# A change to a kernel

A Trainium2 kernel in Tile for eight cores. Each change is traced through the code before it is run; then its result is given, and at the end why.

## The inputs

From the reference program:

~~~python
kernel_name = 'mk_xattn_ffn_d1_seqx_r4_bf0003'
~~~

The reference program's inputs, by name, type and shape, before any split over the cores:

~~~text
x: bfloat16 [32, 112, 256]
ctx_768: bfloat16 [32, 375, 192]
L0_xattn_Wq: bfloat16 [256, 512]
L0_xattn_Wk: bfloat16 [192, 512]
L0_xattn_Wv: bfloat16 [192, 512]
L0_xattn_Wout: bfloat16 [512, 256]
L0_xattn_bout: bfloat16 [256]
L0_ffn_Wr: bfloat16 [256, 8]
L0_ffn_rb: bfloat16 [8]
L0_ffn_W1: bfloat16 [8, 256, 512]
L0_ffn_W2: bfloat16 [8, 512, 256]
L0_ffn_W3: bfloat16 [8, 256, 512]
L0_ffn_Ws1: bfloat16 [256, 512]
L0_ffn_Ws2: bfloat16 [512, 256]
L0_ffn_Ws3: bfloat16 [256, 512]
~~~

## The kernel

This version passes the check below.

~~~python
import concourse.bass as bass
import concourse.tile as tile
from concourse import mybir
from concourse import replica_groups as rg
from concourse import dve_ops
from concourse.masks import make_identity, make_upper_triangular
BF = mybir.dt.bfloat16
F32 = mybir.dt.float32
HF = mybir.dt.float16
ACT = mybir.ActivationFunctionType
ALU = mybir.AluOpType
AX = mybir.AxisListType
NB, T, D, S, C, H, DH = 4, 112, 256, 375, 192, 8, 64
J = 125
TOK = NB * T
E, HID = 8, 512
HT = 2 * T
BIG = 3.0e38
NMIN = 32
ETS = mybir.EngineType
GENG = [ETS.PE, ETS.Activation, ETS.DVE, ETS.Pool]
SHARD = ("core_a", "core_b", "hbm")
def input_shard_spec():
    return {"x": (SHARD, None, None), "ctx_768": (SHARD, None, None)}
def kernel(tc, ins, outs):
    nc = tc.nc
    x_in, ctx_in = ins["x"], ins["ctx_768"]
    out = outs[0]
    with tc.sbuf_pool(name="const", bufs=1) as cp, tc.sbuf_pool(name="work", bufs=3) as wp:
        x = cp.tile([T, NB, D], BF, name="x")
        ctx = cp.tile([J, NB, 3, C], BF, name="ctx")
        wq = cp.tile([128, 2, 512], BF, name="wq")
        wk = cp.tile([128, 512], BF, name="wk")
        wk2 = cp.tile([128, 512], BF, name="wk2")
        wv = cp.tile([128, 512], BF, name="wv")
        wv2 = cp.tile([128, 512], BF, name="wv2")
        wo = cp.tile([128, 4, D], BF, name="wo")
        cr = ctx_in[:, :, :].rearrange("b (p r) c -> p b r c", r=3)
        nc.sync.dma_start(out=ctx[:, 0:1], in_=cr[:, 0:1])
        xr = x_in[:, :, :].rearrange("b t d -> t b d")
        nc.scalar.dma_start(out=x[:, 0:2], in_=xr[:, 0:2])
        nc.sync.dma_start(out=wk[:], in_=ins["L0_xattn_Wk"][0:128, :])
        nc.scalar.dma_start(out=wk2[0:64], in_=ins["L0_xattn_Wk"][128:C, :])
        nc.sync.dma_start(out=wv[:], in_=ins["L0_xattn_Wv"][0:128, :])
        nc.sync.dma_start(out=wv2[0:64], in_=ins["L0_xattn_Wv"][128:C, :])
        nc.scalar.dma_start(out=wq[:], in_=ins["L0_xattn_Wq"][:, :].rearrange("(k p) n -> p k n", p=128))
        nc.sync.dma_start(out=ctx[:, 1:2], in_=cr[:, 1:2])
        nc.scalar.dma_start(out=x[:, 2:4], in_=xr[:, 2:4])
        nc.sync.dma_start(out=ctx[:, 2:4], in_=cr[:, 2:4])
        bout = cp.tile([T, D], BF, name="bout")
        rb = cp.tile([T, E], BF, name="rb")
        wr = cp.tile([128, 2, E], BF, name="wr")
        nc.sync.dma_start(out=bout[:], in_=ins["L0_xattn_bout"][:].unsqueeze(0).to_broadcast([T, D]))
        nc.sync.dma_start(out=rb[:], in_=ins["L0_ffn_rb"][:].unsqueeze(0).to_broadcast([T, E]))
        nc.sync.dma_start(out=wr[:], in_=ins["L0_ffn_Wr"][:, :].rearrange("(k p) n -> p k n", p=128))
        nc.sync.dma_start(out=wo[:], in_=ins["L0_xattn_Wout"][:, :].rearrange("(k p) n -> p k n", p=128))
        ident = cp.tile([128, 128], BF, name="ident")
        w1 = cp.tile([128, 9, 2, HID], BF, name="w1")
        w3 = cp.tile([128, 9, 2, HID], BF, name="w3")
        w2 = cp.tile([128, 9, 4, D], BF, name="w2")
        nc.sync.dma_start(out=w1[:, 8], in_=ins["L0_ffn_Ws1"][:, :].rearrange("(k p) n -> p k n", p=128))
        nc.sync.dma_start(out=w3[:, 8], in_=ins["L0_ffn_Ws3"][:, :].rearrange("(k p) n -> p k n", p=128))
        nc.sync.dma_start(out=w2[:, 8], in_=ins["L0_ffn_Ws2"][:, :].rearrange("(k p) n -> p k n", p=128))
        for e in range(E):
            nc.sync.dma_start(out=w1[:, e], in_=ins["L0_ffn_W1"][e, :, :].rearrange("(k p) n -> p k n", p=128))
            nc.sync.dma_start(out=w3[:, e], in_=ins["L0_ffn_W3"][e, :, :].rearrange("(k p) n -> p k n", p=128))
            nc.sync.dma_start(out=w2[:, e], in_=ins["L0_ffn_W2"][e, :, :].rearrange("(k p) n -> p k n", p=128))
        idh = cp.tile([128, 128], HF, name="idh")
        mhalf = cp.tile([T, NB], F32, name="mhalf")
        qT = cp.tile([128, 4, TOK], HF, name="qT")
        kT = cp.tile([128, 4, NB, S], HF, name="kT")
        v = cp.tile([J, NB, 3, H, DH + 1], HF, name="v")
        ctxT = cp.tile([128, NB, 2, 3, J], BF, name="ctxT")
        xb = cp.tile([T, NB, D], F32, name="xb")
        oT = cp.tile([128, NB, 4, T], HF, name="oT")
        x1 = cp.tile([T, NB, D], F32, name="x1")
        xnT = cp.tile([128, 2, TOK], HF, name="xnT")
        x2T = cp.tile([128, 2, TOK], HF, name="x2T")
        mv = cp.tile([T, 2, NB, 2], F32, name="mv")
        rz = cp.tile([T, NB, 2, 4], F32, name="rz")
        rs = cp.tile([T, 2, NB], F32, name="rs")
        def ln_stats(src, i, b):
            st = wp.tile([T, 6], F32, name="bnst")
            nc.vector.bn_stats(out=st[:], in_=src)
            nc.vector.bn_aggr(out=mv[:, i, b, :], in_=st[:])
        def ln_rstd(i, lo, hi):
            nc.vector.tensor_scalar(out=rs[:, i, lo:hi], in0=mv[:, i, lo:hi, 1], scalar1=1e-5, scalar2=None, op0=ALU.add)
            nc.gpsimd.tensor_tensor(out=rs[:, i, lo:hi], in0=rs[:, i, lo:hi], in1=mhalf[:, 0:hi - lo], op=ALU.pow)
        def ln_apply(dst, src, i, b):
            nc.vector.tensor_scalar(out=dst, in0=src, scalar1=mv[:, i, b, 0:1], scalar2=rs[:, i, b:b + 1], op0=ALU.subtract, op1=ALU.mult)
        xn = cp.tile([T, NB, D], HF, name="xn")
        x2 = cp.tile([128, NB, D], HF, name="x2")
        yT = [cp.tile([128, 2, 704], BF, name=f"yT{i}") for i in range(2)]
        mine = cp.tile([T, NB, D], BF, name="mine")
        every = cp.tile([T, NB, 8, D], BF, name="every")
        orr = out[:, :, :].rearrange("(r b) t d -> t b r d", r=8)
        zz = cp.tile([128, 512], BF, name="zz")
        lt = cp.tile([T, T], BF, name="lt")
        ones = cp.tile([T, 128], BF, name="ones")
        iota1 = cp.tile([128, 256], BF, name="iota1")
        iota8 = cp.tile([T, E], F32, name="iota8")
        slots = cp.tile([T, 2 * HT], HF, name="slots")
        exs = [cp.tile([J, 3, 2, 4, 128], BF, name=f"ex{i}") for i in range(2)]
        class Half:
            pass
        ybuf = [cp.tile([128, 2, 256], BF, name=f"ye{i}") for i in range(5)]
        hs = []
        for i in range(2):
            q = Half()
            q.i, q.b0, q.t0 = i, 2 * i, i * HT
            q.rkm = cp.tile([128, 2, E], F32, name=f"rkm{i}")
            q.ns, q.offv = {}, {}
            q.sp = [nc.tensor.shape_register(i * E + e) for e in range(E)]
            q.sa = [nc.scalar.shape_register(i * E + e) for e in range(E)]
            q.sv = [nc.vector.shape_register(i * E + e) for e in range(E)]
            q.sw = [nc.vector.shape_register(16 + i * E + e) for e in range(E)]
            hs.append(q)
        A, B = hs
        with tc.psum_pool(name="ps", bufs=4) as pp:
            def consts():
                for t in exs:
                    nc.gpsimd.memset(t[:, :, :, :, T:128], 0.0)
                nc.gpsimd.memset(v[:, :, :, :, DH:DH + 1], 1.0)
                nc.gpsimd.tensor_tensor(out=xb[:], in0=x[:], in1=bout[:].unsqueeze(1).to_broadcast([T, NB, D]), op=ALU.add)
                nc.gpsimd.memset(x2[96:128], 0.0)
                nc.gpsimd.memset(ones[:], 1.0)
                make_upper_triangular(nc, lt[:], val=1.0, diag=False)
                nc.gpsimd.iota(iota1[:], pattern=[[1, 256]], base=1, channel_multiplier=0, allow_small_or_imprecise_dtypes=True)
                nc.gpsimd.iota(iota8[:], pattern=[[1, E]], base=0, channel_multiplier=0, allow_small_or_imprecise_dtypes=True)
                nc.gpsimd.iota(slots[:], pattern=[[1, 2 * HT]], base=0, channel_multiplier=0, allow_small_or_imprecise_dtypes=True)
                for q in hs:
                    nc.gpsimd.memset(q.rkm[:], 0.0)
                for t in ybuf:
                    nc.gpsimd.memset(t[:], 0.0)
            def load_ctx(b, eng="v"):
                pt = pp.tile([128, 2, 3, 128], BF, name="mm")
                for r in range(3):
                    nc.tensor.transpose(pt[:, 0, r, 0:J], ctx[:, b, r, 0:128], ident[:J, :J])
                for r in range(3):
                    nc.tensor.transpose(pt[:, 1, r, 0:J], ctxd(b)[:, r], ident[:J, :J])
                evac(eng, ctxT[:, b], pt[:, :, :, 0:J])
            def evac(eng, out, in_):
                (nc.scalar.copy if eng == "a" else nc.vector.tensor_copy)(out=out, in_=in_)
            def ctxd(b):
                return yT[b % 2][0:J, 0, 0:384].rearrange("p (r c) -> p r c", r=3)
            def dup_ctx(b, eng):
                eng.tensor_copy(out=ctxd(b).rearrange("p r (g c) -> p r g c", g=2), in_=ctx[:, b, :, 128:C].unsqueeze(2).to_broadcast([J, 3, 2, 64]))
            def kbanks(b):
                banks[b, 0] = [pp.tile([128, S], F32, name="mm") for _ in range(4)]
            def vbanks(b, tag="mm"):
                if tag == "mm":
                    banks[b, 1] = [pp.tile([J, 512], F32, name="mm") for _ in range(3)]
                else:
                    vtiles[:] = [pp.tile([J, 2, 512], F32, name="s", bufs=2) for _ in range(2)]
                    banks[b, 1] = [t[:, g] for t in vtiles for g in range(2)]
            def k128(b, m, eng=None):
                first = eng is None
                nc.tensor.matmul(banks[b, 0][m][:, 0:S], wk[:, m * 128:(m + 1) * 128], ctxT[:, b, 0].rearrange("p r j -> p (r j)"), start=first, stop=not first)
                if eng:
                    evac(eng, kT[:, m, b, :], banks[b, 0][m][:, 0:S])
            def k64(b, engs=None):
                first = engs is None
                for i in range(2):
                    for g in range(2):
                        m, gs = 2 * i + g, slice(g * 64, (g + 1) * 64)
                        nc.tensor.matmul(banks[b, 0][m][:, 0:S], wk2[gs, m * 128:(m + 1) * 128], ctxT[gs, b, 1].rearrange("p r j -> p (r j)"), start=first, stop=not first)
                    for m in (2 * i, 2 * i + 1):
                        if engs:
                            evac(engs[m], kT[:, m, b, :], banks[b, 0][m][:, 0:S])
            def vpart(b, i):
                return (2, (i - 2) * 256, 256) if b == 0 and i > 1 else (i, 0, 512)
            def vevac(b, i, eng):
                r, c0, n = vpart(b, i)
                evac(eng, v[:, b, r, c0 // DH:(c0 + n) // DH, 0:DH], banks[b, 1][i][:, 0:n].rearrange("p (h d) -> p h d", d=DH))
            def v128(b, i, eng=None):
                r, c0, n = vpart(b, i)
                first = eng is None
                nc.tensor.matmul(banks[b, 1][i][:, 0:n], ctxT[:, b, 0, r, :], wv[:, c0:c0 + n], start=first, stop=not first)
                if eng:
                    vevac(b, i, eng)
            def v64(b, first=True):
                for i in range(len(banks[b, 1])):
                    r, c0, n = vpart(b, i)
                    gs = slice((i % 2) * 64, (i % 2) * 64 + 64)
                    nc.tensor.matmul(banks[b, 1][i][:, 0:n], ctxT[gs, b, 1, r, :], wv2[gs, c0:c0 + n], start=first, stop=not first)
            def qtrans(h):
                pt = pp.tile([128, 2, HT], HF, name="mm")
                for b in range(2):
                    for k in range(2):
                        nc.tensor.transpose(pt[:, k, b * T:(b + 1) * T], xn[:, 2 * h + b, k * 128:(k + 1) * 128], idh[:T, :T])
                nc.vector.tensor_copy(out=xnT[:, :, h * HT:(h + 1) * HT], in_=pt[:])
            def qproj(h, m, eng):
                hs_ = slice(h * HT, (h + 1) * HT)
                pq = pp.tile([128, HT], F32, name="mm")
                for k in range(2):
                    nc.tensor.matmul(pq[:], wq[:, k, m * 128:(m + 1) * 128], xnT[:, k, hs_], start=k == 0, stop=k == 1)
                (nc.scalar.copy if eng == "a" else nc.vector.tensor_copy)(out=qT[:, m, hs_], in_=pq[:])
            def scores(b, r):
                ex = exs[b % 2]
                if 1:
                    s = pp.tile([J, 2, 512], F32, name="s", bufs=2)
                    for m in range(4):
                        for g in range(2):
                            nc.tensor.matmul(s[:, g, m * T:(m + 1) * T], kT[g * 64:(g + 1) * 64, m, b, r * J:(r + 1) * J],
                                             qT[g * 64:(g + 1) * 64, m, b * T:(b + 1) * T], start=True, stop=True)
                    nc.scalar.activation(out=ex[:, r, :, :, 0:T], in_=s[:, :, 0:4 * T].rearrange("p g (m t) -> p g m t", m=4), func=ACT.Exp, scale=0.125)
            def av(b):
                ex = exs[b % 2]
                pos_[b] = []
                for g in range(2):
                    po = pp.tile([128, 4, 128], F32, name="mm")
                    for m in range(4):
                        for r in range(3):
                            nc.tensor.matmul(po[:, m, 0:DH + 1], ex[:, r, g, m, :], v[:, b, r, 2 * m + g, :], start=r == 0, stop=r == 2)
                    pos_[b].append(po)
            def norm(b):
                o = wp.tile([T, 4, 2, DH], HF, name="o", bufs=2)
                for g, po in enumerate(pos_[b]):
                    nc.vector.reciprocal(out=rz[:, b, g], in_=po[0:T, :, DH])
                for g, po in enumerate(pos_[b]):
                    nc.vector.tensor_tensor(out=o[:, :, g], in0=po[0:T, :, 0:DH], in1=rz[:, b, g].unsqueeze(2).to_broadcast([T, 4, DH]), op=ALU.mult)
                os_[b] = o
            def otrans(b, eng="v"):
                pt = pp.tile([128, 4, T], HF, name="mm")
                for m in range(4):
                    nc.tensor.transpose(pt[:, m, :], os_[b][:, m].rearrange("p g d -> p (g d)"), idh[:T, :T])
                (nc.scalar.copy if eng == "a" else nc.vector.tensor_copy)(out=oT[:, b], in_=pt[:])
            os_, pos_, banks, vtiles = {}, {}, {}, []
            def oproj(b):
                px = pp.tile([T, D], F32, name="mm")
                for m in range(4):
                    nc.tensor.matmul(px[:], oT[:, b, m, :], wo[:, m, :], start=m == 0, stop=m == 3)
                nc.vector.tensor_tensor(out=x1[:, b, :], in0=px[:], in1=xb[:, b, :], op=ALU.add)
            def stats2(b, fill=iter(())):
                st = wp.tile([T, 6], F32, name="bnst")
                nc.vector.bn_stats(out=st[:], in_=x1[:, b, :])
                next(fill, None)
                nc.vector.bn_aggr(out=mv[:, 1, b, :], in_=st[:])
                next(fill, None)
                ln_rstd(1, b, b + 1)
                for _ in fill:
                    pass
            def ln2(b):
                ln_apply(x2[0:T, b, :], x1[:, b, :], 1, b)
            def x2t(b, eng="v"):
                pt = pp.tile([128, 2, T], HF, name="mm")
                for k in range(2):
                    nc.tensor.transpose(pt[:, k, :], x2[0:T, b, k * 128:(k + 1) * 128], idh[:T, :T])
                (nc.scalar.copy if eng == "a" else nc.vector.tensor_copy)(out=x2T[:, :, b * T:(b + 1) * T], in_=pt[:])
            def ptile(shape, dt=F32):
                return pp.tile(shape, dt, name="mm")
            def safe1(q):
                z = rz[:, q.b0:q.b0 + 2].rearrange("p b g m -> p (b g m)")
                q.cok = wp.tile([T, 2, 16], BF, name="cok", bufs=1)
                nc.gpsimd.tensor_scalar(out=q.cok[:, 0], in0=z, scalar1=1e-30, scalar2=None, op0=ALU.is_ge)
                nc.gpsimd.tensor_scalar(out=q.cok[:, 1], in0=z, scalar1=1e20, scalar2=None, op0=ALU.is_le)
            def safe2(q):
                pc = ptile([1, 32])
                nc.tensor.matmul(pc[:], ones[:, 0:1], q.cok[:].rearrange("p k z -> p (k z)"), start=True, stop=True)
                q.cnt = wp.tile([1, 1], mybir.dt.int32, name="cnt")
                with nc.allow_low_precision(reason="a count up to 3584"):
                    nc.vector.tensor_reduce(out=q.cnt[:], in_=pc[:], axis=AX.X, op=ALU.add)
            def guard(q):
                _, vals = nc.values_load_multi_w_load_instructions(q.cnt[:], engines=GENG, min_val=0, max_val=32 * T,
                                                                   skip_runtime_bounds_check_because="a sum of 32 x 112 zeros and ones")
                with tc.If(vals[0] < 32 * T, preferred_fallthrough_block=False):
                    for b in (q.b0, q.b0 + 1):
                        exact(b)
                    if q.i:
                        w = wp.tile([1, 1], F32, name="f")
                        nc.scalar.activation(out=w[:], in_=x1[0:1, 0, 0:1], func=ACT.Silu)
            def exact(b):
                p, pn = (mine[:, 2 * i:2 * i + 2, :].rearrange("p b d -> p (b d)")[:, 0:S] for i in range(2))
                pT = yT[1][0:J, 0, 0:3 * T].rearrange("p (r t) -> p r t", r=3)
                of = yT[1][:, 1, 0:4 * T].rearrange("p (m t) -> p m t", m=4)
                for m in range(4):
                    for g in range(2):
                        gs = slice(g * 64, (g + 1) * 64)
                        ps = ptile([T, S])
                        nc.tensor.matmul(ps[:], qT[gs, m, b * T:(b + 1) * T], kT[gs, m, b, :], start=True, stop=True)
                        f = wp.tile([T, 4], F32, name="f")
                        nc.vector.tensor_reduce(out=f[:, 0:1], in_=ps[:], axis=AX.X, op=ALU.max)
                        nc.vector.tensor_scalar(out=f[:, 1:2], in0=f[:, 0:1], scalar1=-0.125, scalar2=None, op0=ALU.mult)
                        nc.scalar.activation(out=p, in_=ps[:], func=ACT.Exp, bias=f[:, 1:2], scale=0.125, accum_out=f[:, 2:3])
                        nc.vector.reciprocal(out=f[:, 3:4], in_=f[:, 2:3])
                        nc.vector.tensor_scalar(out=pn, in0=p, scalar1=f[:, 3:4], scalar2=None, op0=ALU.mult)
                        pt = ptile([J, 3, T], BF)
                        for r in range(3):
                            nc.tensor.transpose(pt[:, r], pn[:, r * J:(r + 1) * J], ident[:T, :T])
                        nc.scalar.copy(out=pT, in_=pt[:])
                        po = ptile([64, T])
                        for r in range(3):
                            nc.tensor.matmul(po[:], v[:, b, r, 2 * m + g, 0:DH], pT[:, r], start=r == 0, stop=r == 2)
                        nc.scalar.copy(out=of[gs, m], in_=po[:])
                px = ptile([T, D])
                for m in range(4):
                    nc.tensor.matmul(px[:], of[:, m], wo[:, m, :], start=m == 0, stop=m == 3)
                nc.vector.tensor_tensor(out=x1[:, b, :], in0=px[:], in1=xb[:, b, :], op=ALU.add)
                stats2(b)
                ln2(b)
                x2t(b)
            def route1(q):
                q.pl = ptile([T, 2, E])
                for b in range(2):
                    for k in range(2):
                        nc.tensor.matmul(q.pl[:, b, :], x2T[:, k, q.t0 + b * T:q.t0 + (b + 1) * T], wr[:, k, :], start=k == 0, stop=k == 1)
                sel = wp.tile([T, 2, E], F32, name="sel")
                lg = wp.tile([T, 2, E], F32, name="lg", bufs=1)
                yield
                nc.vector.scalar_tensor_tensor(out=sel[:], in0=q.pl[:], scalar=0.0625, in1=rb[:].unsqueeze(1).to_broadcast([T, 2, E]), op0=ALU.mult, op1=ALU.add)
                yield
                nc.scalar.copy(out=lg[:], in_=q.pl[:])
                mx = wp.tile([T, 2, 8], F32, name="mx")
                ix = wp.tile([T, 2, 8], mybir.dt.uint32, name="ix")
                yield
                for b in range(2):
                    nc.vector.max(out=mx[:, b], in_=sel[:, b])
                yield
                for b in range(2):
                    nc.vector.max_index(out=ix[:, b], in_max=mx[:, b], in_values=sel[:, b])
                yield
                idx = wp.tile([T, 2, 2], F32, name="idx")
                nc.vector.tensor_copy(out=idx[:].rearrange("p k b -> p b k"), in_=ix[:, :, 0:2])
                yield
                G = wp.tile([T, 2, 4, E], BF, name="G")
                q.G = G
                i8 = iota8[:].unsqueeze(1).to_broadcast([T, 4, E])
                ib = idx[:].rearrange("p k b -> p (k b)").unsqueeze(2).to_broadcast([T, 4, E])
                nc.vector.tensor_tensor(out=G[:, 0], in0=i8, in1=ib, op=ALU.is_equal)
                nc.vector.tensor_tensor(out=G[:, 1], in0=i8, in1=ib, op=ALU.is_gt)
                yield
                q.M = wp.tile([T, 2, 2, E], BF, name="M")
                nc.vector.tensor_tensor(out=q.M[:], in0=G[:, :, 0:2], in1=G[:, :, 2:4], op=ALU.add)
                df = wp.tile([T, 2, E], F32, name="df")
                t2 = wp.tile([T, 2, E], F32, name="t2")
                dl = q.dl = wp.tile([T, 2], F32, name="dl")
                nc.vector.tensor_tensor(out=df[:], in0=G[:, 0, 0:2], in1=G[:, 0, 2:4], op=ALU.subtract)
                yield
                nc.vector.tensor_tensor(out=t2[:], in0=df[:], in1=lg[:], op=ALU.mult)
                yield
                nc.vector.tensor_reduce(out=dl[:], in_=t2[:], axis=AX.X, op=ALU.add)
            def route2(q):
                M = q.M
                rk = ptile([128, 4, 2 * E])
                q.rk = rk
                cn = rk[:, 2, :].rearrange("p (s e) -> p s e", s=2)
                for b in range(2):
                    nc.tensor.matmul(cn, ones[:], M[:, :, b, :], start=b == 0, stop=b == 1)
                nc.tensor.matmul(rk[0:T, 0, 0:E], lt[:], M[:, 0, 0, :], start=True, stop=True)
                nc.tensor.matmul(rk[0:T, 0, E:2 * E], lt[:], M[:, 0, 1, :], start=True, stop=False)
                nc.tensor.matmul(rk[0:T, 0, E:2 * E], ones[:, 0:T], M[:, 0, 0, :], start=False, stop=True)
                yield
                ci = wp.tile([1, 2, E], mybir.dt.int32, name="ci")
                nc.vector.tensor_scalar(out=ci[:, 0], in0=rk[0:1, 2, 0:E], scalar1=float(NMIN), scalar2=None, op0=ALU.max)
                nc.vector.tensor_copy(out=ci[:, 1], in_=rk[0:1, 2, E:2 * E])
                q.ci = ci
                yield
                nc.vector.scalar_tensor_tensor(out=q.rkm[0:T], in0=rk[0:T, 0, :].rearrange("p (b e) -> p b e", b=2), scalar=1.0, in1=M[:, 0], op0=ALU.add, op1=ALU.mult)
                q.pos = wp.tile([T, 2, E], F32, name="pos")
                offc = wp.tile([T, E], F32, name="offc")
                nc.vector.tensor_copy(out=offc[:], in_=rk[0:T, 2, E:2 * E])
                yield
                nc.vector.tensor_tensor(out=q.pos[:], in0=rk[0:T, 0, :].rearrange("p (b e) -> p b e", b=2), in1=offc[:].unsqueeze(1).to_broadcast([T, 2, E]), op=ALU.add)
            def route3(q):
                th = wp.tile([T, 2], F32, name="th")
                nc.scalar.activation(out=th[:], in_=q.dl[:], func=ACT.Tanh, scale=0.03125)
                q.w = wp.tile([T, 2, 2], F32, name="w")
                for k, sg in ((0, 1.0), (1, -1.0)):
                    nc.gpsimd.tensor_scalar(out=q.w[:, k], in0=th[:], scalar1=sg, scalar2=1.0, op0=ALU.mult, op1=ALU.add)
            def late_regs(q):
                _, v4 = nc.values_load_multi_w_load_instructions(q.ci[:, 1, 4:8], engines=[ETS.DVE], min_val=0, max_val=2 * HT,
                                                                 skip_runtime_bounds_check_because="a prefix sum of counts of 448 slots")
                q.offv = {4 + i: v4[i] for i in range(1, 4)}
            def regs(q, engs):
                why = "a count of tokens, at least NMIN, or a prefix sum of counts of 448 slots"
                for e in engs:
                    if e == ETS.Pool:
                        _, q.off = nc.values_load_multi_w_load_instructions(q.ci[:, 1], engines=[e], min_val=0, max_val=2 * HT, skip_runtime_bounds_check_because=why)
                    else:
                        _, q.ns[e] = nc.values_load_multi_w_load_instructions(q.ci[:, 0], engines=[e], min_val=NMIN, max_val=HT, skip_runtime_bounds_check_because=why)
            def shapes(q, h, engs):
                r = slice(h, h + 4)
                for e in engs:
                    ns = q.ns[e][r]
                    if e == ETS.PE:
                        nc.tensor.move_shape(q.sp[r], [[(1, n)] for n in ns])
                    elif e == ETS.DVE:
                        nc.vector.move_shape(q.sv[r], [[(1, n)] for n in ns])
                        nc.vector.move_shape(q.sw[r], [[(1, n), (256, 2)] for n in ns])
                    else:
                        nc.scalar.move_shape(q.sa[r], [[(1, n), (256, 2)] for n in ns])
            def places(q):
                pk = wp.tile([T, 2, 2, E], F32, name="pk")
                nc.vector.tensor_tensor(out=pk[:], in0=q.G[:, 0].rearrange("p (k b) e -> p k b e", k=2),
                                        in1=q.pos[:].unsqueeze(1).to_broadcast([T, 2, 2, E]), op=ALU.mult)
                pkr = wp.tile([T, 2, 2], F32, name="pkr")
                nc.vector.tensor_reduce(out=pkr[:].rearrange("p k b -> p (k b)"), in_=pk[:].rearrange("p k b e -> p (k b) e"), axis=AX.X, op=ALU.add)
                yield
                oh = wp.tile([T, 2, 2, 2 * HT], HF, name="oh", bufs=2)
                q.PT = wp.tile([T, 4, HT], HF, name="PT", bufs=2)
                for b in range(2):
                    for k in range(2):
                        nc.vector.tensor_scalar(out=oh[:, b, k], in0=slots[:], scalar1=pkr[:, k, b:b + 1], scalar2=q.w[:, k, b:b + 1], op0=ALU.is_equal, op1=ALU.mult)
                        yield
                for h in range(2):
                    pr = ptile([T, 2, HT])
                    for c in range(2):
                        for b in range(2):
                            for k in range(2):
                                nc.tensor.matmul(pr[:, c, b * T:(b + 1) * T], oh[:, b, k, (2 * h + c) * T:(2 * h + c + 1) * T], idh[0:T, 0:T], start=k == 0, stop=k == 1)
                    (nc.vector.tensor_copy if q.i else nc.scalar.copy)(out=q.PT[:, 2 * h:2 * h + 2], in_=pr[:, :, :])
                    yield
            def shared_up(q, pr, defer=False, pool=False):
                if pr == 0:
                    q.hTs = wp.tile([128, 4, 256], BF, name="hTs", bufs=2)
                hT = q.hTs
                if 1:
                    pt = pp.tile([128, 2, 2, 256], F32, name="s", bufs=2)
                    for i, w in ((0, w3), (1, w1)):
                        for j in range(2):
                            m = pr * 2 + j
                            for k in range(2):
                                nc.tensor.matmul(pt[:, i, j, 0:HT], w[:, 8, k, m * 128:(m + 1) * 128], x2T[:, k, q.t0:q.t0 + HT], start=k == 0, stop=k == 1)
                    sl = wp.tile([128, 2, 256], BF, name="sl")
                    nc.scalar.activation(out=sl[:, :, 0:HT], in_=pt[:, 0, :, 0:HT], func=ACT.Silu)
                    if pool:
                        up_ = yT[q.i][:].bitcast(F32)
                        nc.scalar.copy(out=up_[:, :, 0:HT], in_=pt[:, 1, :, 0:HT])
                        nc.gpsimd.tensor_tensor(out=hT[:, pr * 2:pr * 2 + 2, 0:HT], in0=up_[:, :, 0:HT], in1=sl[:, :, 0:HT], op=ALU.mult)
                        return
                    mul = lambda: nc.vector.tensor_tensor(out=hT[:, pr * 2:pr * 2 + 2, 0:HT], in0=pt[:, 1, :, 0:HT], in1=sl[:, :, 0:HT], op=ALU.mult)
                    return mul if defer else mul()
            def shared_down(q, b):
                hT = q.hTs
                if 1:
                    py = ptile([T, D])
                    for m in range(4):
                        nc.tensor.matmul(py[:], hT[:, m, b * T:(b + 1) * T], w2[:, 8, m, :], start=m == 0, stop=m == 3)
                    nc.vector.tensor_tensor(out=x1[:, q.b0 + b, :], in0=py[:], in1=x1[:, q.b0 + b, :], op=ALU.add)
            st = {}
            def pick(q, e):
                sv = q.sv[e]
                P = wp.tile([128, 2, 256], BF, name="P", bufs=4)
                st[q.i, e] = P
                for b in range(2):
                    nc.vector.tensor_scalar(out=P[:, b, 0:HT].shape_from_register(sv), in0=iota1[:, 0:HT].shape_from_register(sv),
                                            scalar1=q.rkm[:, b, e:e + 1], scalar2=None, op0=ALU.is_equal)
            def gather(q, e):
                sp, sa = q.sp[e], q.sa[e]
                P = st[q.i, e]
                g = ptile([128, 2, 256])
                for c in range(2):
                    for b in range(2):
                        nc.tensor.matmul(g[:, c, 0:HT].shape_from_register(sp), x2[:, q.b0 + b, c * 128:(c + 1) * 128], P[:, b, 0:HT].shape_from_register(sp),
                                         start=b == 0, stop=b == 1)
                xg = wp.tile([128, 2, 256], BF, name="xg", bufs=5)
                nc.scalar.activation(out=xg[:, :, 0:HT].shape_from_register(sa), in_=g[:, :, 0:HT].shape_from_register(sa), func=ACT.Copy)
                st[q.i, e] = [xg, None]
            def up(q, e, pr):
                sp, sa, sw = q.sp[e], q.sa[e], q.sw[e]
                xg = st[q.i, e][0]
                if pr == 0:
                    st[q.i, e][1] = wp.tile([128, 4, 256], BF, name="hT", bufs=4)
                hT = st[q.i, e][1]
                pt = pp.tile([128, 2, 2, 256], F32, name="s", bufs=2)
                for i, w in ((0, w3), (1, w1)):
                    for j in range(2):
                        m = pr * 2 + j
                        for k in range(2):
                            nc.tensor.matmul(pt[:, i, j, 0:HT].shape_from_register(sp), w[:, e, k, m * 128:(m + 1) * 128],
                                             xg[:, k, 0:HT].shape_from_register(sp), start=k == 0, stop=k == 1)
                sl = wp.tile([128, 2, 256], BF, name="sl")
                nc.scalar.activation(out=sl[:, :, 0:HT].shape_from_register(sa), in_=pt[:, 0, :, 0:HT].shape_from_register(sa), func=ACT.Silu)
                nc.vector.custom_op(dve_ops.TENSOR_MUL_SAT, out=hT[:, pr * 2:pr * 2 + 2, 0:HT].shape_from_register(sw), in0=pt[:, 1, :, 0:HT].shape_from_register(sw),
                                    in1=sl[:, :, 0:HT].shape_from_register(sw), s0=BIG, s1=-BIG)
            def down(q, e):
                sp, sv = q.sp[e], q.sv[e]
                xg, hT = st.pop((q.i, e))
                y = ptile([128, 2, 256])
                for c in range(2):
                    for m in range(4):
                        nc.tensor.matmul(y[:, c, 0:HT].shape_from_register(sp), w2[:, e, m, c * 128:(c + 1) * 128], hT[:, m, 0:HT].shape_from_register(sp),
                                         start=m == 0, stop=m == 3)
                ye = ybuf[(q.i * E + e) % len(ybuf)]
                if q.i and e < 5:
                    nc.vector.tensor_copy(out=ye[:, :, 0:HT].shape_from_register(q.sw[e]), in_=y[:, :, 0:HT].shape_from_register(q.sw[e]))
                else:
                    nc.scalar.activation(out=ye[:, :, 0:HT].shape_from_register(q.sa[e]), in_=y[:, :, 0:HT].shape_from_register(q.sa[e]), func=ACT.Copy)
                if e in q.offv:
                    nc.vector.tensor_copy(out=yT[q.i][:, :, bass.ds(q.offv[e], HT)], in_=ye[:, :, 0:HT])
                else:
                    nc.gpsimd.tensor_copy(out=yT[q.i][:, :, bass.ds(q.off[e], HT)], in_=ye[:, :, 0:HT])
            def combine(q, cc):
                ys = wp.tile([T, 4, D], BF, name="ys", bufs=1)
                for h in range(2):
                    pt = None if q.i else ptile([T, 2, D], BF)
                    for c in range(2 * h, 2 * h + 2):
                        if q.i:
                            pt = pp.tile([T, 1, D], BF, name="s", bufs=2) if h else ptile([T, 1, D], BF)
                        for k in range(2):
                            nc.tensor.transpose(pt[:, 0 if q.i else c % 2, k * 128:(k + 1) * 128], yT[q.i][:, k, c * T:(c + 1) * T], ident[:])
                        if q.i:
                            (nc.vector.tensor_copy if c % 2 else nc.scalar.copy)(out=ys[:, c], in_=pt[:, 0])
                    if not q.i:
                        (nc.vector.tensor_copy if h else nc.scalar.copy)(out=ys[:, 2 * h:2 * h + 2], in_=pt[:])
                    yield
                for b in range(2):
                    py = ptile([T, D])
                    for c in range(4):
                        nc.tensor.matmul(py[:], q.PT[:, c, b * T:(b + 1) * T], ys[:, c, :], start=c == 0, stop=c == 3)
                    bb = q.b0 + b
                    nc.vector.scalar_tensor_tensor(out=mine[:, bb], in0=py[:], scalar=0.5, in1=x1[:, bb, :], op0=ALU.mult, op1=ALU.add)
                    yield
            def send(cc, bs, queues):
                n = 4
                for arm in tc.SwitchCoreId([ETS.Pool] + list(dict.fromkeys(e for e, _ in queues))):
                    rank = arm.logical % 8
                    pas = [rg.PhysicalAddress.from_phys(rg.logical_to_physical_core_id(arm.logical - rank + r, arm.node_id_4), node_id=arm.node_id_4) for r in range(8)]
                    masks = [rg.get_dma_mask_from_physical(p.phys, pas[0].phys) for p in pas]
                    for b in bs:
                        cc.remote_dma(every[:, b, rank], mine[:, b], remote_sem=cc.sems[2 * b + rank // n], pid=pas[0].pnc, routing_id=pas[0].rid, dma_engine_mask=masks[rank])
                    if rank == 0:
                        for g, (_, queue) in enumerate(queues):
                            for b in bs:
                                rs_ = slice(n * g, n * g + n)
                                cc.wait_inc(cc.sems[2 * b + g], sum(bin(m).count("1") for m in masks[rs_]), acquire=[every[:, b, rs_]])
                                queue.dma_start(out=orr[:, b, rs_], in_=every[:, b, rs_])
            def warm(n, cols=512, tag="mm"):
                pd = pp.tile([128, 512] if tag == "mm" else [128, 1024], F32, name=tag, bufs=4 if tag == "mm" else 2)
                for _ in range(n):
                    nc.tensor.matmul(pd[:, 0:cols], zz[:, 0:128], zz[:, 0:cols], start=True, stop=True)
            def attention():
                make_identity(nc, ident[:])
                nc.gpsimd.memset(mhalf[:], -0.5)
                nc.vector.memset(zz[:], 0.0)
                nc.vector.tensor_copy(out=idh[:], in_=ident[:])
                warm(5)
                dup_ctx(0, nc.vector)
                load_ctx(0)
                for w in (wk2, wv2):
                    nc.scalar.copy(out=w[64:128], in_=w[0:64])
                warm(2)
                for b in range(2):
                    ln_stats(x[:, b, :], 0, b)
                ln_rstd(0, 0, 2)
                dup_ctx(1, nc.gpsimd)
                kbanks(0)
                vbanks(0, "s")
                for m in range(4):
                    k128(0, m)
                for i in range(4):
                    v128(0, i)
                for b in range(2):
                    ln_apply(xn[:, b, :], x[:, b, :], 0, b)
                k64(0, "aaav")
                v64(0, False)
                qtrans(0)
                t0, t1 = vtiles
                evac("a", v[:, 0, 2, :, 0:DH].rearrange("p (g h) d -> p g h d", g=2), t1[:, :, 0:256].rearrange("p g (h d) -> p g h d", d=DH))
                evac("v", v[:, 0, 0:2, :, 0:DH], t0[:].rearrange("p r (h d) -> p r h d", d=DH))
                for b in range(2, NB):
                    ln_stats(x[:, b, :], 0, b)
                ln_rstd(0, 2, NB)
                load_ctx(1)
                for b in range(2, NB):
                    dup_ctx(b, nc.gpsimd)
                consts()
                for m in range(4):
                    qproj(0, m, "a")
                scores(0, 0)
                scores(0, 1)
                for b in range(2, NB):
                    ln_apply(xn[:, b, :], x[:, b, :], 0, b)
                ra = route1(A)
                def ra1(k):
                    for _ in range(k):
                        next(ra, None)
                kbanks(1)
                for m in range(4):
                    k128(1, m)
                scores(0, 2)
                k64(1, "vava")
                for b in range(3):
                    n = b + 1
                    if b:
                        for m in range(4):
                            k128(n, m, "va"[m % 2])
                            if m == 0:
                                ln2(b - 1)
                        x2t(b - 1, "a")
                    else:
                        load_ctx(2)
                        qtrans(1)
                        for m in range(4):
                            qproj(1, m, "va"[m % 2])
                    if b == 2:
                        guard(A)
                    av(b)
                    norm(b)
                    if b == 2:
                        ra1(2)
                    if b == 1:
                        load_ctx(b + 2)
                    scores(n, 0)
                    scores(n, 1)
                    vbanks(n)
                    v64(n)
                    otrans(b)
                    if b == 2:
                        ra1(1)
                        v128(n, 0, "a")
                        v128(n, 1, "a")
                        ra1(5)
                        v128(n, 2, "v")
                    else:
                        v128(n, 0, "v")
                        v128(n, 1, "a")
                        v128(n, 2, "a")
                    if b == 1:
                        safe1(A)
                    oproj(b)
                    if b == 2:
                        scores(n, 2)
                        rank = route2(A)
                        next(rank)
                        stats2(b, rank)
                        regs(A, [ETS.DVE, ETS.Pool])
                        shapes(A, 0, [ETS.DVE])
                        A.rest = ra
                    else:
                        stats2(b)
                        if b:
                            safe2(A)
                        scores(n, 2)
                        kbanks(n + 1)
                        k64(n + 1)
            def ffn(cc):
                rb_ = route1(B)
                def rb1(k):
                    for _ in range(k):
                        next(rb_, None)
                tw = wp.tile([1, 1], F32, name="f")
                nc.scalar.activation(out=tw[:], in_=x1[0:1, 0, 0:1], func=ACT.Silu)
                regs(A, [ETS.Activation])
                shapes(A, 0, [ETS.Activation])
                mul0 = shared_up(A, 0, True)
                av(3)
                norm(3)
                shared_up(A, 1, pool=True)
                regs(A, [ETS.PE])
                shapes(A, 0, [ETS.PE])
                pick(A, 0)
                ln2(2)
                otrans(3)
                gather(A, 0)
                x2t(2, "a")
                safe1(B)
                pick(A, 1)
                mul0()
                oproj(3)
                gather(A, 1)
                stats2(3, A.rest)
                pick(A, 2)
                shapes(A, 4, [ETS.DVE, ETS.Activation, ETS.PE])
                items = [(A, 0), (A, 1), (A, 2), (B, -1)] + [(A, e) for e in range(3, E)] + [(B, e) for e in range(E)]
                n = len(items)
                pa, pb, ca, cb = places(A), places(B), combine(A, cc), combine(B, cc)
                def go_up(i, pr):
                    if i < n:
                        q, e = items[i]
                        shared_up(q, pr, pool=pr == 1) if e < 0 else up(q, e, pr)
                def go_pick(i):
                    if i < n and items[i][1] >= 0:
                        pick(*items[i])
                def go_gather(i):
                    if i < n and items[i][1] >= 0:
                        gather(*items[i])
                def go_down(i):
                    if i >= 0:
                        q, e = items[i]
                        if e < 0:
                            shared_down(q, 0)
                        else:
                            down(q, e)
                def nx(g, k=1):
                    return lambda: [next(g, None) for _ in range(k)]
                AL = [ETS.DVE, ETS.Activation, ETS.PE]
                mid = {2: [nx(rb_, 2)]}
                pre = {0: [lambda: shared_down(A, 0), lambda: ln2(3), lambda: safe2(B)], 1: [lambda: x2t(3, "v"), lambda: route3(A)], 2: [nx(rb_, 5)], 3: [nx(rb_, 9)],
                       4: [lambda: [None for _ in route2(B)]], 5: [nx(pa)], 6: [nx(pa)], 7: [nx(pa)], 8: [nx(pa), lambda: shapes(B, 4, AL)], 9: [nx(pa), nx(pb)],
                       10: [nx(pa), nx(pb)], 11: [nx(pa), nx(pb)], 12: [nx(pb)], 13: [nx(pb)], 15: [nx(pb)], 16: [nx(pb)]}
                post = {0: [lambda: shared_down(A, 1)], 1: [lambda: guard(B)],
                        4: [lambda: regs(B, AL + [ETS.Pool]), lambda: route3(B)], 5: [lambda: shapes(B, 0, AL)], 6: [lambda: shared_down(B, 1)],
                        11: [nx(ca)], 12: [nx(ca)], 13: [nx(ca)], 14: [nx(ca, 2), lambda: send(cc, (0, 1), [(ETS.SP, nc.sync)] * 2), lambda: late_regs(B)]}
                def run(table, i):
                    for f in table.get(i, ()):
                        f()
                for i in range(n + 2):
                    go_up(i, 0)
                    go_pick(i + 3)
                    run(mid, i)
                    go_up(i, 1)
                    if i:
                        go_gather(i + 2)
                    run(pre, i)
                    if not i:
                        go_gather(i + 2)
                    go_down(i - 2)
                    run(post, i)
                warm(2)
                for _ in cb:
                    pass
            with tc.collective(replica_groups=[list(range(8))], shared_outs=[every[:]], sems=2 * NB) as cc:
                with tc.manual_schedule(engines={ETS.PE, ETS.Activation, ETS.DVE, ETS.Pool}):
                    attention()
                    ffn(cc)
                send(cc, (2, 3), [(ETS.SP, nc.sync), (ETS.Activation, nc.scalar)])
~~~

## The check

Each version is built for the chip and then run in the instruction-level simulator with its race detector on. The run must end, and the outputs must be finite and agree with the reference within bounds. A version can fail by a data race, a semaphore race, a deadlock, NaN or inf, wrong values, a read of memory that it has not written, or a refusal by the build. The simulator fills memory that was never written with NaN and refuses most reads of bytes that still belong to an earlier tile. Tile gives a tile its slot at its first write; tiles of one tag take their slots in the order in which the code first writes them, while other ready work may be reordered; a deadlock over slots is found when the kernel is built. The race detector takes semaphore waits and drains, with what follows from them, as order. Queue order serves between TensorE's matmuls and transposes, except in the row-tile case below; on another engine it does not order a compute instruction's write after an earlier compute instruction's read, whatever the distance. It also counts as data races, when nothing orders them, two engines on one PSUM bank and 32-partition quadrant, reads included; two matmuls from different row tiles of one tiling mode into one bank and quadrant; and two Pool instructions in which different Q7 cores both read or both write the same 16 partitions, the cores being counted from each operand's start partition. A wait on an engine's compute instruction covers its earlier compute instructions. Most reads of SBUF or PSUM bytes last written under another tensor's name are refused, padding included.

## Change 1, to the kernel above

~~~diff
--- before.py
+++ after.py
@@ -183,8 +183,8 @@
                     r, c0, n = vpart(b, i)
                     gs = slice((i % 2) * 64, (i % 2) * 64 + 64)
                     nc.tensor.matmul(banks[b, 1][i][:, 0:n], ctxT[gs, b, 1, r, :], wv2[gs, c0:c0 + n], start=first, stop=not first)
-            def qtrans(h):
-                pt = pp.tile([128, 2, HT], HF, name="mm")
+            def qtrans(h, tag="mm"):
+                pt = pp.tile([128, 2, HT], HF, name=tag, bufs=4 if tag == "mm" else 2)
                 for b in range(2):
                     for k in range(2):
                         nc.tensor.transpose(pt[:, k, b * T:(b + 1) * T], xn[:, 2 * h + b, k * 128:(k + 1) * 128], idh[:T, :T])
@@ -242,11 +242,12 @@
                     pass
             def ln2(b):
                 ln_apply(x2[0:T, b, :], x1[:, b, :], 1, b)
-            def x2t(b, eng="v"):
-                pt = pp.tile([128, 2, T], HF, name="mm")
+            def x2t(b, eng="v", pt=None):
+                if pt is None:
+                    pt = pp.tile([128, 2, T], HF, name="mm")[:]
                 for k in range(2):
                     nc.tensor.transpose(pt[:, k, :], x2[0:T, b, k * 128:(k + 1) * 128], idh[:T, :T])
-                (nc.scalar.copy if eng == "a" else nc.vector.tensor_copy)(out=x2T[:, :, b * T:(b + 1) * T], in_=pt[:])
+                evac(eng, x2T[:, :, b * T:(b + 1) * T], pt)
             def ptile(shape, dt=F32):
                 return pp.tile(shape, dt, name="mm")
             def safe1(q):
@@ -263,42 +264,43 @@
             def guard(q):
                 _, vals = nc.values_load_multi_w_load_instructions(q.cnt[:], engines=GENG, min_val=0, max_val=32 * T,
                                                                    skip_runtime_bounds_check_because="a sum of 32 x 112 zeros and ones")
+                ta, tb = ptile([128, 512]), ptile([128, 512])
                 with tc.If(vals[0] < 32 * T, preferred_fallthrough_block=False):
                     for b in (q.b0, q.b0 + 1):
-                        exact(b)
+                        exact(b, ta, tb)
                     if q.i:
                         w = wp.tile([1, 1], F32, name="f")
                         nc.scalar.activation(out=w[:], in_=x1[0:1, 0, 0:1], func=ACT.Silu)
-            def exact(b):
+            def exact(b, ta, tb):
                 p, pn = (mine[:, 2 * i:2 * i + 2, :].rearrange("p b d -> p (b d)")[:, 0:S] for i in range(2))
                 pT = yT[1][0:J, 0, 0:3 * T].rearrange("p (r t) -> p r t", r=3)
                 of = yT[1][:, 1, 0:4 * T].rearrange("p (m t) -> p m t", m=4)
                 for m in range(4):
                     for g in range(2):
                         gs = slice(g * 64, (g + 1) * 64)
-                        ps = ptile([T, S])
-                        nc.tensor.matmul(ps[:], qT[gs, m, b * T:(b + 1) * T], kT[gs, m, b, :], start=True, stop=True)
+                        ps = ta[0:T, 0:S]
+                        nc.tensor.matmul(ps, qT[gs, m, b * T:(b + 1) * T], kT[gs, m, b, :], start=True, stop=True)
                         f = wp.tile([T, 4], F32, name="f")
-                        nc.vector.tensor_reduce(out=f[:, 0:1], in_=ps[:], axis=AX.X, op=ALU.max)
+                        nc.vector.tensor_reduce(out=f[:, 0:1], in_=ps, axis=AX.X, op=ALU.max)
                         nc.vector.tensor_scalar(out=f[:, 1:2], in0=f[:, 0:1], scalar1=-0.125, scalar2=None, op0=ALU.mult)
-                        nc.scalar.activation(out=p, in_=ps[:], func=ACT.Exp, bias=f[:, 1:2], scale=0.125, accum_out=f[:, 2:3])
+                        nc.scalar.activation(out=p, in_=ps, func=ACT.Exp, bias=f[:, 1:2], scale=0.125, accum_out=f[:, 2:3])
                         nc.vector.reciprocal(out=f[:, 3:4], in_=f[:, 2:3])
                         nc.vector.tensor_scalar(out=pn, in0=p, scalar1=f[:, 3:4], scalar2=None, op0=ALU.mult)
-                        pt = ptile([J, 3, T], BF)
+                        pt = tb[:].bitcast(BF)[0:J, 0:3 * T].rearrange("p (r t) -> p r t", r=3)
                         for r in range(3):
                             nc.tensor.transpose(pt[:, r], pn[:, r * J:(r + 1) * J], ident[:T, :T])
-                        nc.scalar.copy(out=pT, in_=pt[:])
-                        po = ptile([64, T])
+                        nc.scalar.copy(out=pT, in_=pt)
+                        po = tb[0:64, 0:T]
                         for r in range(3):
-                            nc.tensor.matmul(po[:], v[:, b, r, 2 * m + g, 0:DH], pT[:, r], start=r == 0, stop=r == 2)
-                        nc.scalar.copy(out=of[gs, m], in_=po[:])
-                px = ptile([T, D])
+                            nc.tensor.matmul(po, v[:, b, r, 2 * m + g, 0:DH], pT[:, r], start=r == 0, stop=r == 2)
+                        nc.scalar.copy(out=of[gs, m], in_=po)
+                px = ta[0:T, 0:D]
                 for m in range(4):
-                    nc.tensor.matmul(px[:], of[:, m], wo[:, m, :], start=m == 0, stop=m == 3)
-                nc.vector.tensor_tensor(out=x1[:, b, :], in0=px[:], in1=xb[:, b, :], op=ALU.add)
+                    nc.tensor.matmul(px, of[:, m], wo[:, m, :], start=m == 0, stop=m == 3)
+                nc.vector.tensor_tensor(out=x1[:, b, :], in0=px, in1=xb[:, b, :], op=ALU.add)
                 stats2(b)
                 ln2(b)
-                x2t(b)
+                x2t(b, "v", tb[:].bitcast(HF)[:, 0:HT].rearrange("p (k t) -> p k t", k=2))
             def route1(q):
                 q.pl = ptile([T, 2, E])
                 for b in range(2):
@@ -558,10 +560,10 @@
                 t0, t1 = vtiles
                 evac("a", v[:, 0, 2, :, 0:DH].rearrange("p (g h) d -> p g h d", g=2), t1[:, :, 0:256].rearrange("p g (h d) -> p g h d", d=DH))
                 evac("v", v[:, 0, 0:2, :, 0:DH], t0[:].rearrange("p r (h d) -> p r h d", d=DH))
+                load_ctx(1)
                 for b in range(2, NB):
                     ln_stats(x[:, b, :], 0, b)
                 ln_rstd(0, 2, NB)
-                load_ctx(1)
                 for b in range(2, NB):
                     dup_ctx(b, nc.gpsimd)
                 consts()
@@ -579,26 +581,26 @@
                 for m in range(4):
                     k128(1, m)
                 scores(0, 2)
-                k64(1, "vava")
+                k64(1, "vvva")
+                qtrans(1, "s")
+                load_ctx(2)
+                for m in range(4):
+                    qproj(1, m, "va"[m % 2])
                 for b in range(3):
                     n = b + 1
                     if b:
                         for m in range(4):
                             k128(n, m, "va"[m % 2])
-                            if m == 0:
-                                ln2(b - 1)
-                        x2t(b - 1, "a")
-                    else:
-                        load_ctx(2)
-                        qtrans(1)
-                        for m in range(4):
-                            qproj(1, m, "va"[m % 2])
+                        ln2(b - 1)
+                    av(b)
                     if b == 2:
+                        x2t(1, "a")
                         guard(A)
-                    av(b)
                     norm(b)
+                    if b == 1:
+                        x2t(0, "a")
                     if b == 2:
-                        ra1(2)
+                        ra1(3)
                     if b == 1:
                         load_ctx(b + 2)
                     scores(n, 0)
@@ -607,7 +609,6 @@
                     v64(n)
                     otrans(b)
                     if b == 2:
-                        ra1(1)
                         v128(n, 0, "a")
                         v128(n, 1, "a")
                         ra1(5)
@@ -628,9 +629,9 @@
                         shapes(A, 0, [ETS.DVE])
                         A.rest = ra
                     else:
-                        stats2(b)
                         if b:
                             safe2(A)
+                        stats2(b)
                         scores(n, 2)
                         kbanks(n + 1)
                         k64(n + 1)
~~~

### Trace

1. Hunks in order.
 - `qtrans` gains a tag: "mm" (4 slots) or "s" (2 slots of 4 KiB).
 - `x2t` can take a given PSUM view, and it evacuates through `evac`.
 - `guard` makes `ta, tb` of [128, 512] F32 in tag "mm". `exact` uses views of these two in place of its own tiles.
 - `load_ctx(1)` moves ahead of `ln_stats` for b = 2, 3.
 - `k64(1)` has engines "vvva". `qtrans(1, "s")`, `load_ctx(2)` and `qproj(1, m)` move ahead of the loop.
 - In the loop, `ln2(b - 1)` follows all four `k128`, `av(b)` precedes `x2t(1)` and `guard(A)`, `x2t(0)` follows `norm(1)`, and `ra1(3)` replaces `ra1(2)` plus `ra1(1)`.
 - `safe2(A)` precedes `stats2(1)`.

2. Tag "s" for `qtrans(1)`. The tile is 2 x 224 x 2 = 896 bytes, inside a 4 KiB slot. The first writes run scores(0,0), (0,1), (0,2), qtrans, scores(1,0). The slot for qtrans is the one from scores(0,1), freed by its Exp on ScalarE, and that Exp depends only on the matmuls before it. scores(1,0) then takes the slot that the Exp of (0,2) frees. PSUM stays 4 x 2 + 2 x 4 = 16 KiB. The source `xn[:, 2:4]` is written by the `ln_apply` loop printed above `kbanks(1)`, so its writer precedes the read.

3. `load_ctx(1)` moved up. It reads `ctxd(1)` = yT[1], written by `dup_ctx(1, nc.gpsimd)` earlier in the text. Its copy now stands on the VectorE queue ahead of the statistics of b = 2, 3. Could the Pool work it waits for need those statistics? The Pool queue holds the pow of `ln_rstd(0, 0, 2)`, then dup_ctx(1); the pow of (2, NB) comes after. No cycle. The overwrite of yT[1] by dup_ctx(3) still follows the read in program order and gets a dependency wait.

4. `load_ctx(2)` moved up. It reads yT[0] written by dup_ctx(2), which stands before `consts()`. It writes `ctxT[:, 2]`, which is first read by `k64(2)` at the end of b = 0. Both orders hold.

5. "mm" slots before the loop. kbanks(1) fills all four. `k64(1, "vvva")` evacuates m = 0..2 on VectorE and m = 3 on ScalarE, so load_ctx(2) and four qproj tiles follow as these free. Each qproj tile is copied out by its own next line. av(0) then takes two, and norm(0) frees them. vbanks(1) takes three and otrans(0) the fourth. No tile in this chain waits for a slot that only a later PE instruction frees.

6. b = 1. k128(2, m) frees four; ln2(0) follows. av(1) takes two, norm(1) frees them, x2t(0, "a") one, load_ctx(3) one, vbanks(2) three, otrans(1) one. x2t(0) reads x2 written by ln2(0), which is earlier. At the end come px, then pc from `safe2(A)`, then the four of kbanks(3). px is freed by the add into x1; pc by the `tensor_reduce` into cnt. `cok` comes from safe1(A), ahead of oproj(1) in the text, and reads rz of b = 0, 1, both normed. The swap with stats2(1) makes no wait point backwards.

7. b = 2, the tightest place. After the four k128(3) evacuations: po0, po1 from av(2), the x2t(1) tile, then ta and tb. po0 and po1 stay live across `guard(A)`, since `norm(b)` follows it. Do five tiles in four slots block? x2t(1) is evacuated by a ScalarE copy before the If, so ta takes the fourth slot and tb the slot of x2t. The old exact allocated fresh tiles each pass; the new one asks for no further "mm" slot inside the branch. With both po held, two remain, and two are used.

8. Then `ra1(3)`: the first step writes pl in "mm". norm(2) has been issued on VectorE, which frees po0 and po1. The third step is `nc.scalar.copy(out=lg[:], in_=q.pl[:])`, so pl is freed once sel and lg have read it, before vbanks(3) and otrans(2) need four slots. The copy is now ahead of the Exps of scores(3, ·) on ScalarE. Previously lg came after otrans; the later `ra1(5)` starts at the same generator position as before.

9. Inside exact: row tiles. `qT[gs, ...]` with g = 0 and g = 1 uses rows 0-63 and 64-127, and both now write the same bank of ta. The Trainium skill's PSUM page says different row tiles may not access one bank together. Is there a wait between them? `tensor_reduce` on VectorE and the Exp on ScalarE read ps after the first matmul, and the second matmul must wait for both reads as a write after reads. The first write has therefore landed. The pair is ordered by semaphores, not queue order alone.

10. Also in ta: VectorE reduce and ScalarE Exp on one bank. The Exp takes `f[:, 1:2]`, computed after the reduce, so they are ordered. px goes into ta after the last Exp read; the next b waits for the x1 add that reads px.

11. tb: three bf16 transposes at 2-byte columns 0-335 over 125 partitions, unit step, each run of 112 even and 4-byte aligned. ScalarE copies exactly that view. Then po writes 64 x 112 fp32 with `start=r == 0`, which overwrites, so leftover transpose bits do not matter. ScalarE copies po before the next transpose. The final `x2t` view is 224 half-precision columns, all written by two transposes of x2 with idh, both HF, and it is read in full by VectorE. All are one tile under one name, so the rule on foreign bytes is met. The transpose output dtypes match their inputs (BF with mine, HF with x2).

12. What if the branch is skipped? ta and tb are then never written and nobody outside reads them. They are created outside the If while their first write is inside; how the builder places the release is not in the printed lines, and the printed lines show no access outside the branch.

13. Data state around the If: exact rewrites x1, x2, x2T for b = 0, 1, and route1(A) reads x2T afterwards. It scribbles on yT[1] (ctxd(3), already read by load_ctx(3)) and mine. norm(2) reads only po and rz of b = 2. Nothing live is overwritten.

14. guard(B) runs in `post[1]`. Gathers for A so far were copied out by their activations, shared_down and x2t(3) tiles are evacuated, and B's pl first appears in `mid[2]`. ta and tb find slots.

15. Helper details. `evac` is defined in the same scope. `pt` is an access pattern in both paths, so `pt[:, k, :]` is valid. `bitcast` on a full tile view already appears for yT.

16. Weighing. No step gives a cycle, an unordered bank pair or a missing writer. The riskiest new access is the shared bank ta under alternating row tiles, closed by the reduce and Exp reads between two ps matmuls; next is the hold of po0 and po1 across the If, closed by x2t(1) being copied out first. A small doubt remains over tiles created outside the branch. The forecast is a pass.

Verdict before the run: it passes the check (chance of passing: 77 in 100).

### Result

The version passed the check.

## Why change 1 passed

A near version deadlocked:

~~~text
concourse.bass_interp.DeadlockException: Deadlock detected!
Tile mm_673 (needed by I-672, BassTileConditionalBlock from kernel.py::266) is waiting for a slot of tag 'mm' (without tag= or offset=, a tile's tag is its name) of pool 'ps' (bufs=4); only 2 of that tag's slots are held (by mm_636, mm_649), but this control-flow block can't start until as many are free as its body uses.
If the tiles on a line above must be live at the same time, raise bufs= for their tag or give some of them another tag.
Core 0, ins I-994, InstReciprocal from kernel.py::219 deadlocked waiting for instruction I-672, BassTileConditionalBlock from kernel.py::266 to start in instruction I-994
[cut]
~~~

From that version to this one:

~~~diff
--- before.py
+++ after.py
@@ -243,9 +243,10 @@
             def ln2(b):
                 ln_apply(x2[0:T, b, :], x1[:, b, :], 1, b)
-            def x2t(b, eng="v"):
-                pt = pp.tile([128, 2, T], HF, name="mm")
+            def x2t(b, eng="v", pt=None):
+                if pt is None:
+                    pt = pp.tile([128, 2, T], HF, name="mm")[:]
                 for k in range(2):
                     nc.tensor.transpose(pt[:, k, :], x2[0:T, b, k * 128:(k + 1) * 128], idh[:T, :T])
-                (nc.scalar.copy if eng == "a" else nc.vector.tensor_copy)(out=x2T[:, :, b * T:(b + 1) * T], in_=pt[:])
+                evac(eng, x2T[:, :, b * T:(b + 1) * T], pt)
             def ptile(shape, dt=F32):
                 return pp.tile(shape, dt, name="mm")
@@ -264,11 +265,12 @@
                 _, vals = nc.values_load_multi_w_load_instructions(q.cnt[:], engines=GENG, min_val=0, max_val=32 * T,
                                                                    skip_runtime_bounds_check_because="a sum of 32 x 112 zeros and ones")
+                ta, tb = ptile([128, 512]), ptile([128, 512])
                 with tc.If(vals[0] < 32 * T, preferred_fallthrough_block=False):
                     for b in (q.b0, q.b0 + 1):
-                        exact(b)
+                        exact(b, ta, tb)
                     if q.i:
                         w = wp.tile([1, 1], F32, name="f")
                         nc.scalar.activation(out=w[:], in_=x1[0:1, 0, 0:1], func=ACT.Silu)
-            def exact(b):
+            def exact(b, ta, tb):
                 p, pn = (mine[:, 2 * i:2 * i + 2, :].rearrange("p b d -> p (b d)")[:, 0:S] for i in range(2))
                 pT = yT[1][0:J, 0, 0:3 * T].rearrange("p (r t) -> p r t", r=3)
@@ -277,27 +279,27 @@
                     for g in range(2):
                         gs = slice(g * 64, (g + 1) * 64)
-                        ps = ptile([T, S])
-                        nc.tensor.matmul(ps[:], qT[gs, m, b * T:(b + 1) * T], kT[gs, m, b, :], start=True, stop=True)
+                        ps = ta[0:T, 0:S]
+                        nc.tensor.matmul(ps, qT[gs, m, b * T:(b + 1) * T], kT[gs, m, b, :], start=True, stop=True)
                         f = wp.tile([T, 4], F32, name="f")
-                        nc.vector.tensor_reduce(out=f[:, 0:1], in_=ps[:], axis=AX.X, op=ALU.max)
+                        nc.vector.tensor_reduce(out=f[:, 0:1], in_=ps, axis=AX.X, op=ALU.max)
                         nc.vector.tensor_scalar(out=f[:, 1:2], in0=f[:, 0:1], scalar1=-0.125, scalar2=None, op0=ALU.mult)
-                        nc.scalar.activation(out=p, in_=ps[:], func=ACT.Exp, bias=f[:, 1:2], scale=0.125, accum_out=f[:, 2:3])
+                        nc.scalar.activation(out=p, in_=ps, func=ACT.Exp, bias=f[:, 1:2], scale=0.125, accum_out=f[:, 2:3])
                         nc.vector.reciprocal(out=f[:, 3:4], in_=f[:, 2:3])
                         nc.vector.tensor_scalar(out=pn, in0=p, scalar1=f[:, 3:4], scalar2=None, op0=ALU.mult)
-                        pt = ptile([J, 3, T], BF)
+                        pt = tb[:].bitcast(BF)[0:J, 0:3 * T].rearrange("p (r t) -> p r t", r=3)
                         for r in range(3):
                             nc.tensor.transpose(pt[:, r], pn[:, r * J:(r + 1) * J], ident[:T, :T])
-                        nc.scalar.copy(out=pT, in_=pt[:])
-                        po = ptile([64, T])
+                        nc.scalar.copy(out=pT, in_=pt)
+                        po = tb[0:64, 0:T]
                         for r in range(3):
-                            nc.tensor.matmul(po[:], v[:, b, r, 2 * m + g, 0:DH], pT[:, r], start=r == 0, stop=r == 2)
-                        nc.scalar.copy(out=of[gs, m], in_=po[:])
-                px = ptile([T, D])
+                            nc.tensor.matmul(po, v[:, b, r, 2 * m + g, 0:DH], pT[:, r], start=r == 0, stop=r == 2)
+                        nc.scalar.copy(out=of[gs, m], in_=po)
+                px = ta[0:T, 0:D]
                 for m in range(4):
-                    nc.tensor.matmul(px[:], of[:, m], wo[:, m, :], start=m == 0, stop=m == 3)
-                nc.vector.tensor_tensor(out=x1[:, b, :], in0=px[:], in1=xb[:, b, :], op=ALU.add)
+                    nc.tensor.matmul(px, of[:, m], wo[:, m, :], start=m == 0, stop=m == 3)
+                nc.vector.tensor_tensor(out=x1[:, b, :], in0=px, in1=xb[:, b, :], op=ALU.add)
                 stats2(b)
                 ln2(b)
-                x2t(b)
+                x2t(b, "v", tb[:].bitcast(HF)[:, 0:HT].rearrange("p (k t) -> p k t", k=2))
             def route1(q):
                 q.pl = ptile([T, 2, E])
~~~

The weak place is b = 2, where `av(b)` now runs before `guard(A)` and `norm(b)` after it. The two `po` tiles of `av(2)` therefore hold two of the four "mm" slots while the conditional block waits to start. The message gives the rule: the block "can't start until as many are free as its body uses".

In the near version `exact` made its own tiles (`ps = ptile([T, S])`, `pt`, `po`, `px`, and one in `x2t(b)`) inside the If. The message says the block was waiting with "only 2 of that tag's slots" held, so its body's need exceeded the two left. The reciprocal named in the message, likely that of `norm(2)`, which would free the `po` tiles, waited for the block. That closes the cycle.

Here `ta, tb = ptile([128, 512]), ptile([128, 512])` limits the body to two tiles, and `exact` and its `x2t` take only views of them. Two held plus two needed is four. The tile of `x2t(1, "a")`, made before the guard, is copied out by ScalarE ahead of the If, so it does not count. In the earlier kernel `guard(A)` stood before `av(b)`, so no `po` tile was held there.

On a chip. No chip run of this version is shown, and a pass in the simulator leaves that open.

The trace in hindsight. The forecast was right. Step 7 decided it: two `po` tiles held, two slots left, two used, with x2t(1) copied out first. It did not state the rule as the message puts it, that the block "can't start until as many are free as its body uses"; its "asks for no further "mm" slot inside the branch" gives the right count. Step 12's doubt about tiles made outside the If but written inside rested on unseen builder behaviour; the pass settles it for the build. Step 9 closes the row-tile risk in `ta` by the reads between the two matmuls; the pass shows no reported race there, and whether the run entered the branch is not shown.

To carry over. When work that holds pool slots is moved ahead of a Tile conditional block and released only after it, add the slots held to those the block's body uses of that tag and compare the sum with bufs.
